# A change to a kernel

A Trainium2 kernel in raw Bass for eight cores. Each change is traced through the code before it is run; then its result is given, and at the end why.

## The inputs

The reference program's inputs, by name, type and shape, before any split over the cores:

~~~text
L0_attn_hidden_states: float32 [1, 8192, 2048]
L0_attn_Wq: float32 [2048, 2048]
L0_attn_Wk: float32 [2048, 2048]
L0_attn_Wv: float32 [2048, 2048]
L0_attn_Wo: float32 [2048, 2048]
L0_attn_bo: float32 [2048]
L0_ffn_w1: float32 [5632, 2048]
L0_ffn_w2: float32 [5632, 2048]
L0_ffn_w3: float32 [2048, 5632]
~~~

## The kernel

This version passes the check below. Parts that the changes do not touch are left out, as marked.

~~~python
import numpy as np
import ml_dtypes
from collections import namedtuple
import concourse.bass as bass
import concourse.mybir as mybir
from concourse.bass_utils import run_bass_kernel_spmd
F32 = mybir.dt.float32
BF16 = mybir.dt.bfloat16
I16 = mybir.dt.int16
AF = mybir.ActivationFunctionType
ALU = mybir.AluOpType
AX = mybir.AxisListType
BF16NP = ml_dtypes.bfloat16
NCORES = 8
T = 1024
S = 8192
D = 2048
FF = 5632
NFC = 44
NDC = 16
NPAIR = 15
NBLK = 14
CSH = 20.0
NEG = -1.0e9
EPS_LN = 1.0e-5
EPS_Q = 1.0e-8
LAG = 3
NABS2 = 14
SWAP = [i ^ 16 for i in range(32)]
Step = namedtuple("Step", "n p qc kt o masked run i last")
Group = namedtuple("Group", "kind p part index")
def plan():
    steps, runs, base = [], [], []
    def add_run(p, qc, kts):
        r = len(runs)
        for i, kt in enumerate(kts):
            d = kt - (qc * 4 if p == 15 else 4 + qc * 4)
            diag = 0 <= d < 4 and not (p == 15 and kt >= 8)
            steps.append(Step(len(steps), p, qc, kt, d * 128 if diag else 0, diag,
                              r, i, i == len(kts) - 1))
        runs.append((p, qc, len(steps) - 1))
# ... lines 42 to 55 left out
    def add_groups(items):
        out = []
        for kind, p, part in items:
            out.append(Group(kind, p, part, len(groups)))
            groups.append(out[-1])
        return out
    before = add_groups([("v", 0, 0), ("k", 0, 0), ("q", 0, 0), ("v", 0, 1),
                         ("k", 0, 1), ("q", 15, 0), ("kg", -2, 0), ("vg", -2, 0)])
# ... lines 64 to 76 left out
    for p in range(NPAIR):
# ... lines 78 to 83 left out
        cum = [round(total * sum(w[:i + 1]) / sum(w)) for i in range(len(ns))]
        for i, n in enumerate(ns):
            lo = cum[i - 1] if i else 0
            share.append((lo, cum[i]))
            for g in slot[p]:
                k = 16 * (slot[p].index(g) + 1)
                if lo < k <= cum[i]:
                    done.setdefault(n, []).append(g)
    back, na = {}, 0
    for p in range(NPAIR):
        at = []
        if p == 0:
            at += [(0, "stat", 0), (3, "norm", 0), (4, "stat", 1), (6, "norm", 1),
                   (7, "stat", 2), (9, "norm", 2), (10, "stat", 3), (12, "norm", 3)]
            at += [(16, "stat", 4), (19, "norm", 4), (20, "stat", 5), (22, "norm", 5),
                   (23, "stat", 6), (24, "norm", 6), (25, "stat", 7), (27, "norm", 7)]
        elif p < 13:
            t = 4 * p + 4
            at += [(12, "stat", t), (15, "norm", t), (16, "stat", t + 1),
                   (18, "norm", t + 1), (20, "stat", t + 2), (22, "norm", t + 2),
                   (24, "stat", t + 3), (26, "norm", t + 3)]
        if p:
            for i in ((1, 4, 7, 10) if p < 14 else (1, 4, 7, 10, 14, 18)):
                if na < NFC + NABS2:
                    at.append((i, "abs", na))
                    na += 1
        for i, kind, x in at:
            back.setdefault(base[p] + i, []).append((kind, x))
    assert na == NFC + NABS2
    return steps, runs, base, before, slot, share, done, back
STEPS, RUNS, BASE, BEFORE, SLOT, SHARE, DONE, BACK = plan()
NSTEP = len(STEPS)
NITER = NSTEP + LAG + 1
STAGED = [u for n in range(NITER) for u in BACK.get(n, []) if u[0] != "norm"]
PLACE = {u: i for i, u in enumerate(STAGED)}
VALUES = [g for gs in [BEFORE] + SLOT for g in gs if g.kind[0] == "v"]
VSEQ = {g: i for i, g in enumerate(VALUES)}
class Engine:
    def __init__(self):
        self.last = None
class Count:
    def __init__(self, sem, name, table, engine=None):
        self.sem, self.name, self.table, self.engine = sem, name, table, engine
        self.n = 0
    def up(self, step=None, by=1):
        self.n += by
        if step is not None:
            self.table[self.name, step] = self.n
        if self.engine is not None:
            self.engine.last = (self.sem, self.n)
        return self.sem, by
    def at(self, step):
        if "complete" in self.table:
            return self.sem, self.table[self.name, step]
        return self.sem, 1
def build_nc(table):
    nc = bass.Bass(target_bir_lowering=False, dynamic_dma_scratch_size=8192)
    d_xhal = nc.dram_tensor("x_hal", [1536, D], F32, kind="ExternalInput")
    d_xg = nc.dram_tensor("x_glob", [S, D], F32, kind="ExternalInput")
    d_wq = nc.dram_tensor("wq_t", [16, 128, D], F32, kind="ExternalInput")
    d_wk = nc.dram_tensor("wk_t", [16, 128, D], F32, kind="ExternalInput")
    d_wv = nc.dram_tensor("wv_t", [16, 128, D], F32, kind="ExternalInput")
    d_wo = nc.dram_tensor("wo_t", [16, 128, D], F32, kind="ExternalInput")
    d_bo = nc.dram_tensor("bo_bc", [128, D], F32, kind="ExternalInput")
    d_w1 = nc.dram_tensor("w1_t", [NFC, 128, D], F32, kind="ExternalInput")
    d_w2 = nc.dram_tensor("w2_t", [NFC, 128, D], F32, kind="ExternalInput")
    d_w3 = nc.dram_tensor("w3_t", [NFC, 128, D], F32, kind="ExternalInput")
    d_cl = nc.dram_tensor("cos_loc", [128, 1536], BF16, kind="ExternalInput")
    d_sl = nc.dram_tensor("sin_loc", [128, 1536], BF16, kind="ExternalInput")
    d_cg = nc.dram_tensor("cos_glob", [128, S], BF16, kind="ExternalInput")
    d_sg = nc.dram_tensor("sin_glob", [128, S], BF16, kind="ExternalInput")
    d_msk = nc.dram_tensor("triangle", [128, 256], BF16, kind="ExternalInput")
    d_bl = nc.dram_tensor("bias_loc", [128, 24], F32, kind="ExternalInput")
    d_bg = nc.dram_tensor("bias_glob", [128, 128], F32, kind="ExternalInput")
    d_id = nc.dram_tensor("identb", [128, 128], BF16, kind="ExternalInput")
    d_y = nc.dram_tensor("y", [T, D], F32, kind="ExternalOutput")
    d_r1 = nc.dram_tensor("r1", [T, D], F32, kind="Internal")
    from contextlib import ExitStack
    es = ExitStack()
    with es:
        E = es.enter_context
        AB = E(nc.sbuf_tensor("AB", [128, 45056], BF16))
        XA = E(nc.sbuf_tensor("XA", [128, 24576], BF16))
        MID = E(nc.sbuf_tensor("MID", [128, 16384], BF16))
        WQS = E(nc.sbuf_tensor("WQS", [128, 8192], BF16))
        XS = E(nc.sbuf_tensor("XS", [128, 2048], F32))
        AUX = E(nc.sbuf_tensor("AUX", [128, 7168], BF16))
        EXT = E(nc.sbuf_tensor("EXT", [128, 3072], BF16))
        BIA = E(nc.sbuf_tensor("BIA", [128, 152], F32))
        IDE = E(nc.sbuf_tensor("IDE", [128, 128], BF16))
        TRI = E(nc.sbuf_tensor("TRI", [128, 256], BF16))
        ONB = E(nc.sbuf_tensor("ONB", [128, 64], BF16))
        STT = E(nc.sbuf_tensor("STT", [128, 16], F32))
        SM = E(nc.sbuf_tensor("SM", [128, 32], F32))
        BNL = E(nc.sbuf_tensor("BNL", [128, 48], F32))
        AS = E(nc.sbuf_tensor("AS", [128, 88], F32))
        AB32 = AB.bitcast(F32)
        XA32 = XA.bitcast(F32)
        MID32 = MID.bitcast(F32)
        WQS32 = WQS.bitcast(F32)
        AUX32 = AUX.bitcast(F32)
        EXT32 = EXT.bitcast(F32)
        attn = lambda p, qc: AB[:, p * 1024 + qc * 512:p * 1024 + qc * 512 + 512]
        attn_fm = lambda p: AB[:, p * 1024:(p + 1) * 1024]
        KG = lambda kt: AB[:, 16384 + kt * 128:16384 + (kt + 1) * 128]
        KGB = lambda kt: AB[:, 16384 + kt * 128:16384 + kt * 128 + 512]
        VG = lambda kt: AB[:, 24576 + kt * 128:24576 + (kt + 1) * 128]
        VGB = lambda kt: AB[:, 24576 + kt * 128:24576 + kt * 128 + 512].rearrange(
            "p (k c) -> p k c", k=4)
        GAO = lambda qc: AB32[:, 16384 + qc * 1024:16384 + qc * 1024 + 512]
        GAD = lambda qc: AB32[:, 16384 + qc * 1024 + 512:16384 + qc * 1024 + 1024]
        xg = lambda dc: AB[:, 36864 + dc * 512:36864 + (dc + 1) * 512]
        xg3 = AB[:, 36864:45056].rearrange("p (d t) -> p d t", d=16)
        xln = lambda dc, c0, c1: XA[:, dc * 1536 + c0:dc * 1536 + c1]
        xa3 = XA[:, 0:24576].rearrange("p (d t) -> p d t", d=16)
        QL = lambda p, c0, c1: MID[:, p % 2 * 1024 + c0:p % 2 * 1024 + c1]
        QGL = lambda c0, c1: EXT[:, c0:c1]
        KL = lambda p, c0, c1: MID[:, 2048 + p % 2 * 1536 + c0:2048 + p % 2 * 1536 + c1]
        VT = lambda g: MID[:, 5120 + VSEQ[g] % 2 * 512:5632 + VSEQ[g] % 2 * 512]
        VL = lambda p, kt: MID[:, 7168 + p % 2 * 1536 + kt * 128:7296 + p % 2 * 1536 + kt * 128]
        VLB = lambda p, third: MID[:, 7168 + p % 2 * 1536 + third * 512:
                                   7680 + p % 2 * 1536 + third * 512].rearrange(
                                       "p (k c) -> p k c", k=4)
        EX = lambda n: MID[:, 10240 + n % 4 * 1024:11264 + n % 4 * 1024]
        EX3 = lambda n: EX(n).rearrange("p (h q) -> p h q", h=2)
        XLT = MID[:, 14336:16384]
        WQ, WK, WV = WQS[:, 0:2048], WQS[:, 2048:4096], WQS[:, 4096:6144]
        WKG, WVG = WQS[:, 6144:8192], AB[:, 14336:16384]
        WQG = AB[:, 4096:6144]
        CG, SG = EXT[:, 1024:1536], EXT[:, 1536:2048]
        T1, T2 = MID[:, 6144:6656], MID[:, 6656:7168]
        REC = EXT32[:, 1024:1536]
        CL = lambda c0, c1: AUX[:, 4096 + c0:4096 + c1]
        SL = lambda c0, c1: AUX[:, 5632 + c0:5632 + c1]
        TRI3 = TRI[:].rearrange("p (h q) -> p h q", h=2)
        stage = [XS[:, 0:2048], AUX32[:, 0:2048]]
        pstage = stage + [AB32[:, 3072:5120], AB32[:, 5120:7168]]
        PXLT = [XLT, AB[:, 32768:34816]]
        bl_c = lambda qc, kt: BIA[:, qc * 12 + kt:qc * 12 + kt + 1]
        bg_c = lambda qc, kt: BIA[:, 24 + qc * 64 + kt:25 + qc * 64 + kt]
        bnl = lambda pp: BNL[:, pp * 24:(pp + 1) * 24]
        EPSC, EPS8 = STT[:, 0:1], STT[:, 1:2]
        RG = lambda m: STT[:, 2 + m:3 + m]
        ASR = lambda m: STT[:, 5 + m:6 + m]
        GL = lambda m: STT[:, 8 + m:9 + m]
        S4 = lambda pp, i: SM[:, pp * 16 + i:pp * 16 + i + 1]
        ONE = EXT32[:, 1024:1152]
        def wo_t(i):
            if i < 12:
                return XA[:, i * 2048:(i + 1) * 2048]
            return AB[:, 36864 + (i - 12) * 2048:36864 + (i - 11) * 2048]
        BOBC = AUX32[:, 0:2048]
        APJ = lambda par: AB32[:, 8192 + par * 2048:10240 + par * 2048]
        X4 = lambda par: AB32[:, 12288 + par * 2048:14336 + par * 2048]
        XN = AB[:, 32768:34816]
        JUNK4 = AB[:, 34816:36864]
        mid3 = MID.rearrange("p (d t) -> p d t", d=16)
        xln2 = lambda dc, c0, c1: MID[:, dc * 1024 + c0:dc * 1024 + c1]
        hid = lambda j: AB[:, j * 1024:(j + 1) * 1024]
        WST = lambda k: XS[:, 0:2048] if k == 0 else XA32[:, (k - 1) * 2048:k * 2048]
        AW = lambda k: XA32[:, 6144 + k * 2048:8192 + k * 2048]
        QI = lambda k: (AUX[:, 4096:6144] if k == 0 else AUX[:, 0:2048]).bitcast(I16)
        w12q = lambda n: WQS[:, n % 4 * 2048:(n % 4 + 1) * 2048]
        W3S = lambda k: XS[:, 0:2048] if k == 0 else AUX32[:, 0:2048]
        W3Q = lambda k: XA[:, 12288 + k * 2048:14336 + k * 2048]
        W3Q2 = lambda k: WQS[:, k * 2048:(k + 1) * 2048]
        W3R = lambda j: XA[:, j * 512:(j + 1) * 512]
        TMPO = AUX32[:, 3072:3584]
        BST = XA32[:, 11264:11456]
        def acc3(tc, c):
            if c < 2:
                return MID32[:, tc * 1024 + c * 512:tc * 1024 + (c + 1) * 512]
            return WQS32[:, tc * 512:(tc + 1) * 512]
        pSA = E(nc.psum_tensor("pSA", [128, 1024], F32))
        pSB = E(nc.psum_tensor("pSB", [128, 1024], F32))
        pAV = E(nc.psum_tensor("pAV", [128, 512], F32))
        pDN = E(nc.psum_tensor("pDN", [128, 512], F32))
        pG = E(nc.psum_tensor("pG", [128, 512], F32))
        pT = E(nc.psum_tensor("pT", [128, 1024], BF16))
# ... lines 263 to 265 left out
        pS3 = [pSA.rearrange("p (h q) -> p h q", h=2), pSB.rearrange("p (h q) -> p h q", h=2)]
        pF = [pG[:], pT32[:]]
        banks = [pSA[:, 0:512], pSA[:, 512:1024], pSB[:, 0:512], pSB[:, 512:1024],
                 pAV[:], pDN[:], pG[:], pT32[:]]
        def sem(name):
            return E(nc.semaphore(name))
        ET, EV, EA = Engine(), Engine(), Engine()
# ... lines 273 to 275 left out
        dcount = lambda name: Count(sem(name), name, table)
        t_prj, t_sc, t_av = tcount("t_prj"), tcount("t_sc"), tcount("t_av")
        t_gam, t_tr, t_wo, t_up, t_dn = (tcount("t_gam"), tcount("t_tr"), tcount("t_wo"),
                                         tcount("t_up"), tcount("t_dn"))
        v_ln, v_rope, v_abs, v_msk = (vcount("v_ln"), vcount("v_rope"), vcount("v_abs"),
                                      vcount("v_msk"))
        v_nrm, v_gam, v_tr, v_wo = (vcount("v_nrm"), vcount("v_gam"), vcount("v_tr"),
                                    vcount("v_wo"))
        v_r1, v_xn, v_q, v_hid = vcount("v_r1"), vcount("v_xn"), vcount("v_q"), vcount("v_hid")
        v_acc, v_out = vcount("v_acc"), vcount("v_out")
        a_ln, a_exp, a_val, a_den = (acount("a_ln"), acount("a_exp"), acount("a_val"),
                                     acount("a_den"))
        a_gam, a_wo, a_sig, a_out = (acount("a_gam"), acount("a_wo"), acount("a_sig"),
# ... lines 289 to 305 left out
        def kt0(g):
            return (g.p + 2) * 4
        def run_ended(n):
            return [(r, p, qc) for r, (p, qc, e) in enumerate(RUNS) if e + LAG == n]
        def turned(g):
            return m_vg.at(g.p) if len(g.kind) == 2 else m_v[g.part].at(g.p)
# ... lines 312 to 315 left out
        def wbuf(n):
            return 0 if n < 4 else n % 4
        def wprev(n):
            if n in (5, 6, 7):
                return None
            return n - 1 if n < 5 else n - 4
        up_order = [(n, 0) for n in range(4)] + [(n, 1) for n in range(4)]
# ... lines 323 to 326 left out
        up_at = {g: i for i, g in enumerate(up_order)}
        def up_bank(g):
            return banks[up_at[g] % 8]
        def beside(n):
            if n < 4:
                return []
            if n < NFC:
                k = n - 4
                lo, hi = [min(NFC, NABS2 + (30 * x + 33) // 34) for x in (k, k + 1)]
                return [(1, j) for j in range(lo, hi)]
            k = n - NFC
            lo, hi = [min(NFC, (44 * x + 38) // 39) for x in (k, k + 1)]
            return [(2, j) for j in range(lo, hi)]
        summed = [a for n in range(2 * NFC) for a in beside(n)]
        aplace = {a: i for i, a in enumerate(summed)}
        abs_after = {}
        for n_ in range(2 * NFC):
            for a_ in beside(n_):
                abs_after[a_] = n_
        assert summed == [(1, j) for j in range(NABS2, NFC)] + [(2, j) for j in range(NFC)]
        units = []
        for c in range(3):
            for u in range(11):
                units.append((c, u))
                if c == 1 and u % 2 == 1 and u < 11:
                    units.append((3, u // 2))
                if c == 2 and u < 6:
                    units.append((3, 5 + u))
        place = {cu: i for i, cu in enumerate(units)}
        @block.tensor
        def _(t):
            def product(g, dc):
                kind, p, part = g.kind, g.p, g.part
                if dc == 0:
                    if g.index >= 2:
                        h = before_of[g.index - 2]
                        t.wait_ge(*(a_val.at(h) if h.kind[0] == "v" else v_rope.at(("raw", h))))
                    if kind == "kg" and p >= 0:
                        t.wait_ge(*m_g.at(4 * p + 3))
                    if kind in ("kg", "vg") and p == -2:
                        t.wait_ge(*l_wg["qkv".index(kind[0])].at(0))
                    elif kind == "q" and p == 15:
                        t.wait_ge(*l_wg[0].at(0))
                    elif len(kind) == 1:
                        t.wait_ge(*l_wqkv["qkv".index(kind)].at(p))
                if kind == "q":
                    w = WQG if p == 15 else WQ
                    x = xln(dc, 512 + part * 512, 1024 + part * 512)
                elif len(kind) == 1:
                    w = WK if kind == "k" else WV
                    x = xln(dc, part * 512, part * 512 + 512)
                else:
                    w = WKG if kind == "kg" else WVG
                    x = xg(dc) if p >= 0 else xln(dc, 1536 + p * 512, 2048 + p * 512)
                i = t.matmul(pF[g.index % 2], w[:, dc * 128:(dc + 1) * 128], x,
                             start=(dc == 0), stop=(dc == NDC - 1))
                if dc == NDC - 1:
                    i.then_inc(*t_prj.up(g))
            def scores(s):
                n, p, kt = s.n, s.p, s.kt
                if n >= 2:
                    t.wait_ge(*a_exp.at(n - 2))
                if s.i == 0:
                    t.wait_ge(*v_rope.at(("out", "q", p, s.qc)))
                if kt % 4 == 0 or s.i == 0:
                    if p < 15:
                        t.wait_ge(*v_rope.at(("out", "k", p, kt // 4)))
                    else:
                        t.wait_ge(*v_rope.at(("out", "kg", kt // 4 - 2, 0)))
                k = KG(kt) if p == 15 else KL(p, kt * 128, kt * 128 + 128)
                c0, c1 = s.qc * 512 + s.o, s.qc * 512 + 512
                q = QGL(c0, c1) if p == 15 else QL(p, c0, c1)
                for h in range(2):
# ... lines 400 to 403 left out
            def values(s):
# ... lines 405 to 422 left out
                i.then_inc(*t_av.up(n))
            before_of = [g for g in BEFORE] + [g for gs in SLOT for g in gs]
            t.wait_ge(*l_c.at("all"))
            for i, g in enumerate(BEFORE):
                if i in (0, 2):
                    t.wait_ge(*m_l[0].at(4 * (i // 2) + 2))
# ... lines 429 to 433 left out
            for p in range(NPAIR):
                for n in range(BASE[p], BASE[p + 1]):
# ... lines 436 to 438 left out
                    for k in range(*SHARE[n]):
                        product(SLOT[p][k // 16], k % 16)
            for n in range(NSTEP - LAG, NSTEP):
                values(STEPS[n])
            t.wait_ge(*v_gam.at(("sum", 0)))
            t.matmul(pG[:, 0:1], ONE, ASR(0), start=True, stop=True).then_inc(*t_gam.up(0))
            def transposes2(tc):
                for rnd, dst in ((0, pG16), (1, pT)):
                    t.wait_ge(*v_xn.at(tc))
                    if tc:
                        t.wait_ge(*v_tr.at(("f", tc - 1, rnd)))
                    for k in range(8):
                        i = t.transpose(dst[:, k * 128:(k + 1) * 128],
                                        XN[:, (rnd * 8 + k) * 128:(rnd * 8 + k + 1) * 128],
                                        IDE[:])
                    i.then_inc(*t_tr.up(("f", tc, rnd)))
# ... lines 455 to 471 left out
            def consumed(i):
                n, th = up_order[i]
                if n == "gamma":
                    return a_gam.at(th)
                return a_sig.at((n, th)) if n < NFC else v_hid.at((n, th))
# ... lines 477 to 504 left out
                                t.wait_ge(*consumed(last_up[tc]))
                            elif j == 0:
                                t.wait_ge(*(a_out.at(("acc", c - 1, tc)) if tc % 2
                                            else v_acc.at((c - 1, tc))))
                            if c == 0 and tc == 0 and j >= 40:
                                t.wait_ge(*v_hid.at((j + NFC, 1)))
                            i = t.matmul(banks[tc],
                                         hid(j)[:, tc * 128:(tc + 1) * 128],
                                         q[:, jj * 512:(jj + 1) * 512],
                                         start=(j == 0), stop=(j == 43))
                            if j == 43:
                                i.then_inc(*t_dn.up((c, tc)))
                            elif jj == 3 and tc == 7:
                                i.then_inc(*t_dn.up(("unit", c, u)))
            for tc in range(8):
                t.wait_ge(*(a_out.at(("acc", 2, tc)) if tc % 2 else v_acc.at((2, tc))))
                for j in range(NFC):
                    if tc == 0 and j % 4 == 0:
                        t.wait_ge(*v_q.at(("w3", 3, j // 4)))
                    i = t.matmul(banks[tc], hid(j)[:, tc * 128:(tc + 1) * 128],
                                 W3R(j), start=(j == 0), stop=(j == 43))
                i.then_inc(*t_dn.up((3, tc)))
        @block.vector
        def _(v):
            def stat(src, pp, key):
                for c in range(4):
                    i = v.bn_stats(bnl(pp)[:, c * 6:(c + 1) * 6], src[:, c * 512:(c + 1) * 512])
                i.then_inc(*v_ln.up())
                v.wait_ge(*EV.last)
                v.bn_aggr(SM[:, pp * 16:pp * 16 + 2], bnl(pp)).then_inc(
                    *v_ln.up(("var",) + key))
            def norm(src, pp, dst, key):
                v.wait_ge(*a_ln.at(("rstd",) + key))
                v.tensor_scalar(dst, src, S4(pp, 0), S4(pp, 3), ALU.subtract,
                                ALU.mult).then_inc(*v_ln.up(("xlt",) + key))
            def rope(g):
                v.wait_ge(*t_prj.at(g))
                if g.kind == "kg" and g.p >= 0:
                    v.wait_ge(*l_cg.at(g.p))
                    cos, sin = CG, SG
                else:
                    c0 = {"q": 512 + g.part * 512, "k": g.part * 512,
                          "kg": 1536 + g.p * 512}[g.kind]
                    cos, sin = CL(c0, c0 + 512), SL(c0, c0 + 512)
                if g.kind == "kg":
                    dst = KGB(kt0(g))
                elif g.kind == "k":
                    dst = KL(g.p, g.part * 512, g.part * 512 + 512)
                else:
                    dst = (QGL if g.p == 15 else lambda a, b: QL(g.p, a, b))(
                        g.part * 512, g.part * 512 + 512)
                src = pF[g.index % 2]
                v.wait_ge(*EV.last)
                v.tensor_tensor(T2, src, sin, ALU.mult).then_inc(*v_rope.up())
                v.tensor_tensor(T1, src, cos, ALU.mult).then_inc(*v_rope.up(("raw", g)))
                v.wait_ge(*EV.last)
                v.stream_shuffle(T2, T2, SWAP).then_inc(*v_rope.up())
                v.wait_ge(*EV.last)
                v.tensor_tensor(dst, T1, T2, ALU.add).then_inc(
                    *v_rope.up(("out", g.kind, g.p, g.part)))
            def absum(src, col, ready, key):
                v.wait_ge(*ready)
                v.tensor_reduce(AS[:, col:col + 1], src, AX.X, ALU.add,
                                apply_absolute_value=True).then_inc(*v_abs.up(key))
            def abs_total(m):
                c0 = 44 if m == 1 else 0
                v.wait_ge(*EV.last)
                v.tensor_reduce(ASR(m), AS[:, c0:c0 + 44], AX.X,
                                ALU.add).then_inc(*v_gam.up(("sum", m)))
            def mask(s):
                x = EX3(s.n)[:, :, s.o:s.o + 128]
                v.wait_ge(*a_exp.at(s.n))
                v.tensor_tensor(x, x, TRI3, ALU.mult).then_inc(*v_msk.up(s.n))
            def leave(r, p, qc):
                n = RUNS[r][2]
                if p < 15:
                    v.wait_ge(*a_den.at(r))
                    v.tensor_tensor(attn(p, qc), pAV[:], REC, ALU.mult).then_inc(*v_nrm.up(r))
                    return
                v.wait_ge(*t_av.at(n))
                if r == first_run[qc]:
                    v.tensor_copy(GAO(qc), pAV[:]).then_inc(*v_nrm.up())
                    v.tensor_copy(GAD(qc), pDN[:]).then_inc(*v_nrm.up(r))
                else:
                    v.wait_ge(*EV.last)
                    v.tensor_tensor(GAO(qc), GAO(qc), pAV[:], ALU.add).then_inc(*v_nrm.up())
                    v.tensor_tensor(GAD(qc), GAD(qc), pDN[:], ALU.add).then_inc(*v_nrm.up(r))
            v.memset(ONB[:], 1.0).then_inc(*v_gam.up())
            v.memset(EPSC, EPS_LN).then_inc(*v_gam.up())
            v.memset(EPS8, EPS_Q).then_inc(*v_gam.up("ones"))
            v.wait_ge(*l_c.at("all"))
            for tt in range(12):
                v.wait_ge(*l_p[tt % 4].at(tt))
                stat(pstage[tt % 4], tt % 2, ("l", tt))
                if tt >= 2:
                    v.wait_ge(*m_l[tt % 2].at(tt - 2))
                norm(pstage[tt % 4], tt % 2, PXLT[tt % 2], ("l", tt))
                if 7 <= tt:
                    g = [h for h in BEFORE if h.kind[0] != "v"][tt - 7:tt - 6]
                    for h in g:
                        rope(h)
            for n in range(NITER):
                if 0 < n <= NSTEP and STEPS[n - 1].masked:
                    mask(STEPS[n - 1])
                for g in DONE.get(n - 1, []):
                    if g.kind[0] != "v":
                        rope(g)
                for kind, x in BACK.get(n, []):
                    if kind == "abs":
                        q = PLACE[kind, x]
                        absum(stage[q % 2], x, l_s[q % 2].at(q), x)
                    elif kind == "stat":
                        q = PLACE[kind, x]
                        v.wait_ge(*l_s[q % 2].at(q))
                        stat(stage[q % 2], x % 2, ("g", x))
                    else:
                        q = PLACE["stat", x]
                        v.wait_ge(*(m_g.at(x - 1) if x else m_l[0].at(10)))
                        norm(stage[q % 2], x % 2, XLT, ("g", x))
                for r, p, qc in run_ended(n):
                    leave(r, p, qc)
            for qc in range(2):
                v.wait_ge(*a_den.at(("g", qc)))
                v.tensor_tensor(attn(15, qc), GAO(qc), REC, ALU.mult).then_inc(
                    *v_nrm.up("all" if qc else ("g", 0)))
            v.wait_ge(*EV.last)
            v.memset(ONE, 1.0).then_inc(*v_gam.up())
            abs_total(0)
            def quantise(src, m, tmp, dst, key, free):
                v.wait_ge(*EV.last)
                v.tensor_scalar(tmp, src, RG(m), -1.0, ALU.mult,
                                ALU.max).then_inc(*v_q.up(("staged", key)))
                if free is not None:
                    v.wait_ge(*free)
                v.wait_ge(*EV.last)
                v.tensor_scalar(dst, tmp, 1.0, None, ALU.min).then_inc(*v_q.up(key))
            def quant12(n):
                v.wait_ge(*l_w12[wbuf(n)].at(n))
                if n in (0, NFC):
                    v.wait_ge(*a_gam.at(n // NFC))
                quantise(WST(wbuf(n)), n // NFC, QI(n % 2 if n >= 4 else 0), w12q(n), n,
                         t_up.at((n - 4, 1)) if n >= 4 else None)
            def ap_tile(tc):
                pp = tc % 2
# ... lines 649 to 658 left out
                v.wait_ge(*EV.last)
                v.tensor_scalar(S4(pp, 5), S4(pp, 4), -1.0 / D, None,
                                ALU.mult).then_inc(*v_wo.up(("mean", tc)))
            def r1_tile(tc):
                pp = tc % 2
                v.wait_ge(*a_wo.at(("rstd", tc)))
                v.wait_ge(*EV.last)
                v.tensor_scalar(S4(pp, 9), S4(pp, 5), S4(pp, 8), None,
                                ALU.mult).then_inc(*v_r1.up(("shift", tc)))
                v.wait_ge(*a_wo.at(("x", tc)))
# ... lines 669 to 671 left out
                v.wait_ge(*EV.last)
                v.tensor_scalar(S4(pp, 11), S4(pp, 10), -1.0 / D, None,
                                ALU.mult).then_inc(*v_r1.up(("mean", tc)))
            def xn_tile(tc):
                pp = tc % 2
                v.wait_ge(*a_wo.at(("rstd2", tc)))
                v.wait_ge(*EV.last)
                if tc:
                    v.wait_ge(*t_tr.at(("f", tc - 1, 1)))
                v.tensor_scalar(XN, X4(pp), S4(pp, 11), S4(pp, 14), ALU.add,
                                ALU.mult).then_inc(*v_xn.up(tc))
            def xln2_tile(tc):
                for rnd, src in ((0, pG16), (1, pT)):
                    v.wait_ge(*t_tr.at(("f", tc, rnd)))
                    v.wait_ge(*EV.last)
                    v.tensor_copy(mid3[:, rnd * 8:(rnd + 1) * 8, tc * 128:(tc + 1) * 128],
                                  src[:]).then_inc(*v_tr.up(("f", tc, rnd)))
            v.wait_ge(*l_bo.at("all"))
            for tc in range(8):
# ... lines 691 to 698 left out
            def hidden(n, th):
                h = hid(n - NFC)[:, th * 512:(th + 1) * 512]
                v.wait_ge(*t_up.at((n, th)))
                v.wait_ge(*a_sig.at((n - NFC, th)))
                v.tensor_tensor(h, up_bank((n, th)), h, ALU.mult).then_inc(*v_hid.up((n, th)))
            def quant3(i):
# ... lines 705 to 708 left out
                if c == 3:
                    dst, free = XA[:, u * 2048:(u + 1) * 2048], None
                    if u == 6:
                        free = t_dn.at((1, 7))
                elif c < 2:
                    k = c * 11 + u
                    dst = W3Q(k % 4)
                    free = None
                    if k >= 4:
                        pc, pu = divmod(k - 4, 11)
                        free = t_dn.at(("unit", pc, pu) if pu < 10 else (pc, 7))
                else:
                    dst = W3Q2(u % 4)
                    free = t_dn.at(("unit", c, u - 4)) if u >= 4 else None
                    if u == 0:
                        free = t_up.at((2 * NFC - 1, 1))
# ... lines 725 to 761 left out
                               acc3(tc, c)).then_inc(*v_out.up())
            for tc in range(8):
                pp = tc % 2
                v.wait_ge(*t_dn.at((3, tc)))
                v.wait_ge(*EV.last)
                v.bn_stats(BST[:, tc * 24 + 18:tc * 24 + 24],
                           banks[tc][:]).then_inc(*v_out.up())
                v.wait_ge(*EV.last)
                v.bn_aggr(SM[:, pp * 16:pp * 16 + 2],
                          BST[:, tc * 24:(tc + 1) * 24]).then_inc(*v_out.up(("var", tc)))
                v.wait_ge(*a_out.at(tc))
                v.wait_ge(*EV.last)
                for c in range(4):
                    src = acc3(tc, c) if c < 3 else banks[tc][:]
                    v.tensor_scalar(acc3(tc, min(c, 2)) if c < 3 else TMPO,
                                    src, S4(pp, 0), S4(pp, 3), ALU.subtract,
                                    ALU.mult).then_inc(*v_out.up())
                v.wait_ge(*l_r1[pp].at(tc))
                for c in range(4):
                    v.wait_ge(*EV.last)
                    o = W3S(pp)[:, c * 512:(c + 1) * 512]
                    v.tensor_tensor(o, o, acc3(tc, c) if c < 3 else TMPO,
                                    ALU.add).then_inc(*v_out.up(("out", tc, c)))
        @block.scalar
        def _(a):
            def rstd(pp, key):
                a.wait_ge(*v_ln.at(("var",) + key))
                a.activation(S4(pp, 2), S4(pp, 1), AF.Ln, bias=EPSC).then_inc(*a_ln.up())
                a.wait_ge(*EA.last)
                a.activation(S4(pp, 3), S4(pp, 2), AF.Exp,
                             scale=-0.5).then_inc(*a_ln.up(("rstd",) + key))
            def value(g):
                a.wait_ge(*t_prj.at(g))
                if VSEQ[g] >= 2:
                    a.wait_ge(*turned(VALUES[VSEQ[g] - 2]))
                a.activation(VT(g), pF[g.index % 2], AF.Copy).then_inc(*a_val.up(g))
            def inverse(den, key):
                if EA.last is not None:
                    a.wait_ge(*EA.last)
                a.activation(REC, den, AF.Ln).then_inc(*a_den.up())
                a.wait_ge(*EA.last)
                a.activation(REC, REC, AF.Exp, scale=-1.0).then_inc(*a_den.up(key))
            a.wait_ge(*l_c.at("all"))
            a.wait_ge(*v_gam.at("ones"))
            for tt in range(12):
                rstd(tt % 2, ("l", tt))
                if tt in (7, 8):
                    value(VALUES[tt - 7])
            value(VALUES[2])
            before = None
            for n in range(NITER):
                if n < NSTEP:
                    s = STEPS[n]
                    a.wait_ge(*t_sc.at(n))
                    if n >= 4:
                        a.wait_ge(*t_av.at(n - 4))
                    a.activation(EX3(n)[:, :, s.o:512], pS3[n % 2][:, :, s.o:512], AF.Exp,
                                 bias=(bg_c if s.p == 15 else bl_c)(s.qc, s.kt),
                                 scale=0.125).then_inc(*a_exp.up(n))
                for r, p, qc in run_ended(n):
                    if p < 15:
                        a.wait_ge(*t_av.at(RUNS[r][2]))
                        if before is not None:
                            a.wait_ge(*v_nrm.at(before))
                        inverse(pDN[:], r)
                        before = r
                for g in DONE.get(n - 1, []):
                    if g.kind[0] == "v":
                        value(g)
                for kind, x in BACK.get(n - 1, []):
                    if kind == "stat":
                        rstd(x % 2, ("g", x))
            for qc in range(2):
                a.wait_ge(*v_nrm.at(len(RUNS) - 1))
                if qc:
                    a.wait_ge(*v_nrm.at(("g", 0)))
                inverse(GAD(qc), ("g", qc))
            def gamma(m, src):
                a.wait_ge(*t_gam.at(m))
                a.wait_ge(*EA.last)
                a.activation(GL(m), src, AF.Ln, scale=1.0 / (float(FF) * D),
                             bias=EPS8).then_inc(*a_gam.up())
                a.wait_ge(*EA.last)
                a.activation(RG(m), GL(m), AF.Exp, scale=-1.0).then_inc(*a_gam.up(m))
            gamma(0, pG[:, 0:1])
            for tc in range(8):
                pp = tc % 2
                a.wait_ge(*v_wo.at(("mean", tc)))
                a.wait_ge(*EA.last)
                a.activation(JUNK4, APJ(pp), AF.Square, bias=S4(pp, 5),
                             accum_out=S4(pp, 6)).then_inc(*a_wo.up())
                a.wait_ge(*EA.last)
                a.activation(S4(pp, 7), S4(pp, 6), AF.Ln, bias=EPSC,
                             scale=1.0 / D).then_inc(*a_wo.up())
                a.wait_ge(*EA.last)
                a.activation(S4(pp, 8), S4(pp, 7), AF.Exp,
                             scale=-0.5).then_inc(*a_wo.up(("rstd", tc)))
                a.wait_ge(*l_x4[pp].at(tc))
                a.wait_ge(*v_r1.at(("shift", tc)))
                a.activation(X4(pp), X4(pp), AF.Identity,
                             bias=S4(pp, 9)).then_inc(*a_wo.up(("x", tc)))
                a.wait_ge(*v_r1.at(("mean", tc)))
                a.wait_ge(*EA.last)
                a.activation(JUNK4, X4(pp), AF.Square, bias=S4(pp, 11),
                             accum_out=S4(pp, 12)).then_inc(*a_wo.up())
                a.wait_ge(*EA.last)
# ... lines 868 to 884 left out
            for c in range(3):
                for tc in range(1, 8, 2):
                    a.wait_ge(*t_dn.at((c, 7 if c == 2 else tc)))
                    a.wait_ge(*EA.last)
                    a.activation(acc3(tc, c), banks[tc][:],
                                 AF.Copy).then_inc(*a_out.up(("acc", c, tc)))
            for tc in range(8):
                pp = tc % 2
# ... lines 893 to 900 left out
        def _(g):
            srcs = (d_wq, d_wk, d_wv)
            def pair_weight(k, p):
                g.dma_start((WQ, WK, WV)[k], srcs[k].ap()[p, :, :]).then_inc(
                    *l_wqkv[k].up(p, 16))
# ... lines 906 to 909 left out
            for p in range(NPAIR):
                for h in SLOT[p]:
                    if h.kind == "kg" and h.p == 0:
                        for dst, src in ((CG, d_cg), (SG, d_sg)):
                            g.dma_start(dst, src.ap()[:, 1024:1536]).then_inc(
                                *l_cg.up(0, 16))
                    if h.p == p and len(h.kind) == 1 and p < 14:
                        g.wait_ge(*t_prj.at(h))
                        pair_weight("qkv".index(h.kind), p + 1)
                    if h.kind == "kg" and 0 <= h.p < NBLK - 1:
                        g.wait_ge(*v_rope.at(("out", "kg", h.p, 0)))
                        c0 = 1024 + (h.p + 1) * 512
                        for dst, src in ((CG, d_cg), (SG, d_sg)):
                            g.dma_start(dst, src.ap()[:, c0:c0 + 512]).then_inc(
                                *l_cg.up(h.p + 1, 16))
                    if h.kind == "vg" and h.p == NBLK - 1:
                        g.wait_ge(*t_prj.at(h))
                        for i in range(12, 16):
                            g.dma_start(wo_t(i), d_wo.ap()[i, :, :]).then_inc(
                                *l_wo.up(None, 16))
            g.wait_ge(*t_prj.at(SLOT[14][-1]))
            for i in range(12):
                g.dma_start(wo_t(i), d_wo.ap()[i, :, :]).then_inc(
                    *l_wo.up("all" if i == 11 else None, 16))
        @block.sync
        def _(y):
            def pload(tt):
                y.dma_start(pstage[tt % 4], d_xhal.ap()[tt * 128:(tt + 1) * 128, :]).then_inc(
                    *l_p[tt % 4].up(tt, 16))
            def sload(q):
                if q >= len(STAGED):
                    return
                kind, x = STAGED[q]
                if kind == "stat":
                    src = d_xg.ap()[1024 + x * 128:1152 + x * 128, :]
                else:
                    src = (d_w2 if x >= NFC else d_w1).ap()[x % NFC, :, :]
                y.dma_start(stage[q % 2], src).then_inc(*l_s[q % 2].up(q, 16))
            def turn_values(h):
                y.wait_ge(*a_val.at(h))
                if len(h.kind) == 2:
                    y.dma_start_transpose(VGB(kt0(h)), VT(h)).then_inc(*m_vg.up(h.p, 16))
                    return
                if h.p >= 2:
                    last = [e for p, qc, e in RUNS if p == h.p - 2 and qc == 1][0]
                    y.wait_ge(*t_av.at(last))
                y.dma_start_transpose(VLB(h.p, h.part), VT(h)).then_inc(
                    *m_v[h.part].up(h.p, 16))
            y.dma_start(pstage[0], d_xhal.ap()[0:128, :]).then_inc(*l_p[0].up(0, 16))
            for dst, src in ((BIA[:, 0:24], d_bl.ap()), (BIA[:, 24:152], d_bg.ap()),
                             (IDE[:], d_id.ap()), (TRI[:], d_msk.ap()),
                             (CL(0, 1536), d_cl.ap()), (SL(0, 1536), d_sl.ap())):
                y.dma_start(dst, src).then_inc(*l_c.up("all", 16))
            for tt in range(1, 4):
                pload(tt)
            for tt in range(12):
                y.wait_ge(*v_ln.at(("xlt", "l", tt)))
                y.dma_start_transpose(xa3[:, :, tt * 128:(tt + 1) * 128],
                                      PXLT[tt % 2]).then_inc(*m_l[tt % 2].up(tt, 16))
                if tt < 8:
                    pload(tt + 4)
                elif tt < 10:
                    sload(tt - 8)
                if tt in (8, 9):
                    turn_values(VALUES[tt - 8])
            turn_values(VALUES[2])
            for n in range(NITER):
                for h in DONE.get(n - 1, []):
                    if h.kind[0] == "v":
                        turn_values(h)
                for kind, x in BACK.get(n, []):
                    if kind == "norm":
                        if x % 4 == 0 and x:
                            y.wait_ge(*t_prj.at([h for h in SLOT[x // 4 - 1] if h.kind == "vg"
                                                 and h.p == x // 4 - 1][0]))
                        y.wait_ge(*v_ln.at(("xlt", "g", x)))
# ... lines 986 to 997 left out
            def wload12(n):
                if n and wprev(n) is not None:
                    y.wait_ge(*v_q.at(("staged", wprev(n))))
                y.dma_start(WST(wbuf(n)), (d_w2 if n >= NFC else d_w1).ap()[n % NFC, :, :]
                            ).then_inc(*l_w12[wbuf(n)].up(n, 16))
            def aload(a):
                m, j = summed[a]
                if a >= 3:
                    y.wait_ge(*v_abs.at(("up",) + summed[a - 3]))
                y.dma_start(AW(a % 3), (d_w3 if m == 2 else d_w2).ap()[j, :, :]).then_inc(
                    *l_aw[a % 3].up(a, 16))
# ... lines 1009 to 1028 left out
            def wload3(i):
                c, u = units[i]
                if i >= 2:
                    y.wait_ge(*v_q.at(("staged", ("w3",) + units[i - 2])))
                elif i == 0:
                    y.wait_ge(*v_q.at(("staged", 84)))
                else:
                    y.wait_ge(*v_q.at(87))
                y.dma_start(
                    W3S(i % 2).rearrange("p (j c) -> p j c", j=4),
                    d_w3.ap()[u * 4:(u + 1) * 4, :, c * 512:(c + 1) * 512].rearrange(
                        "j p c -> p j c")).then_inc(*l_w3[i % 2].up((c, u), 16))
# ... lines 1041 to 1064 left out
ORDER = np.concatenate([np.arange(0, 16), np.arange(32, 48),
                        np.arange(16, 32), np.arange(48, 64)])
def _rope_tables(pos):
    inv = 1.0 / (10000.0 ** (np.arange(0, 64, 2, dtype=np.float64) / 64.0))
    ang = pos[None, :].astype(np.float64) * inv[:, None]
    ang64 = np.concatenate([ang, ang], 0)[ORDER]
    c = np.cos(ang64)
    s = np.sin(ang64) * np.where(ORDER < 32, 1.0, -1.0)[:, None]
    c = np.concatenate([c, c], 0).astype(np.float32)
    s = np.concatenate([s, s], 0).astype(np.float32)
    return c.astype(BF16NP), s.astype(BF16NP)
def kernel(L0_attn_hidden_states, L0_attn_Wq, L0_attn_Wk, L0_attn_Wv,
# ... lines 1077 to 1087 left out
    def qkv_tiles(W):
        t = W.reshape(16, 128, 16, 128).transpose(0, 3, 2, 1)
        return np.ascontiguousarray(t).reshape(16, 128, 2048)
    rows = (np.arange(32)[:, None] * 64 + ORDER[None, :]).reshape(-1)
    wq_t = qkv_tiles(Wq[rows])
    wk_t = qkv_tiles(Wk[rows])
# ... lines 1094 to 1096 left out
    def ffn_tiles(w):
        t = w.reshape(44, 128, 16, 128).transpose(0, 3, 2, 1)
        return np.ascontiguousarray(t).reshape(44, 128, 2048)
# ... lines 1100 to 1102 left out
    r = np.arange(128)
    tri = (r[:, None] <= r[None, :])
    triangle = np.concatenate([tri, tri], 1).astype(BF16NP)
    identb = np.eye(128, dtype=BF16NP)
# ... lines 1107 to 1146 left out
    y = np.concatenate([res.results[c]["y"] for c in range(NCORES)], 0)
    return y[None].astype(np.float32)
~~~

## The check

Each version is built for the chip and then run in the instruction-level simulator with its race detector on. The run must end, and the outputs must be finite and agree with the reference within bounds. A version can fail by a data race, a semaphore race, a deadlock, NaN or inf, wrong values, a read of memory that it has not written, or a refusal by the build. The simulator fills memory that was never written with NaN and refuses most reads of bytes that still belong to an earlier tile.

## Change 1, to the kernel above

~~~diff
--- before.py
+++ after.py
@@ -117,6 +117,7 @@
 STAGED = [u for n in range(NITER) for u in BACK.get(n, []) if u[0] != "norm"]
 PLACE = {u: i for i, u in enumerate(STAGED)}
 VALUES = [g for gs in [BEFORE] + SLOT for g in gs if g.kind[0] == "v"]
+ROPED = [g for gs in [BEFORE] + SLOT for g in gs if g.kind[0] != "v"]
 VSEQ = {g: i for i, g in enumerate(VALUES)}
 class Engine:
     def __init__(self):
@@ -168,7 +169,7 @@
         WQS = E(nc.sbuf_tensor("WQS", [128, 8192], BF16))
         XS = E(nc.sbuf_tensor("XS", [128, 2048], F32))
         AUX = E(nc.sbuf_tensor("AUX", [128, 7168], BF16))
-        EXT = E(nc.sbuf_tensor("EXT", [128, 3072], BF16))
+        EXT = E(nc.sbuf_tensor("EXT", [128, 3584], BF16))
         BIA = E(nc.sbuf_tensor("BIA", [128, 152], F32))
         IDE = E(nc.sbuf_tensor("IDE", [128, 128], BF16))
         TRI = E(nc.sbuf_tensor("TRI", [128, 256], BF16))
@@ -213,6 +214,7 @@
         CG, SG = EXT[:, 1024:1536], EXT[:, 1536:2048]
         T1, T2 = MID[:, 6144:6656], MID[:, 6656:7168]
         REC = EXT32[:, 1024:1536]
+        RAW = EXT[:, 3072:3584]
         CL = lambda c0, c1: AUX[:, 4096 + c0:4096 + c1]
         SL = lambda c0, c1: AUX[:, 5632 + c0:5632 + c1]
         TRI3 = TRI[:].rearrange("p (h q) -> p h q", h=2)
@@ -360,7 +362,7 @@
                 if dc == 0:
                     if g.index >= 2:
                         h = before_of[g.index - 2]
-                        t.wait_ge(*(a_val.at(h) if h.kind[0] == "v" else v_rope.at(("raw", h))))
+                        t.wait_ge(*a_val.at(h))
                     if kind == "kg" and p >= 0:
                         t.wait_ge(*m_g.at(4 * p + 3))
                     if kind in ("kg", "vg") and p == -2:
@@ -538,7 +540,7 @@
                 v.tensor_scalar(dst, src, S4(pp, 0), S4(pp, 3), ALU.subtract,
                                 ALU.mult).then_inc(*v_ln.up(("xlt",) + key))
             def rope(g):
-                v.wait_ge(*t_prj.at(g))
+                v.wait_ge(*a_val.at(g))
                 if g.kind == "kg" and g.p >= 0:
                     v.wait_ge(*l_cg.at(g.p))
                     cos, sin = CG, SG
@@ -553,7 +555,7 @@
                 else:
                     dst = (QGL if g.p == 15 else lambda a, b: QL(g.p, a, b))(
                         g.part * 512, g.part * 512 + 512)
-                src = pF[g.index % 2]
+                src = RAW
                 v.wait_ge(*EV.last)
                 v.tensor_tensor(T2, src, sin, ALU.mult).then_inc(*v_rope.up())
                 v.tensor_tensor(T1, src, cos, ALU.mult).then_inc(*v_rope.up(("raw", g)))
@@ -795,6 +797,11 @@
                 if VSEQ[g] >= 2:
                     a.wait_ge(*turned(VALUES[VSEQ[g] - 2]))
                 a.activation(VT(g), pF[g.index % 2], AF.Copy).then_inc(*a_val.up(g))
+            def raw(g, prior):
+                a.wait_ge(*t_prj.at(g))
+                if prior is not None:
+                    a.wait_ge(*v_rope.at(("raw", prior)))
+                a.activation(RAW, pF[g.index % 2], AF.Copy).then_inc(*a_val.up(g))
             def inverse(den, key):
                 if EA.last is not None:
                     a.wait_ge(*EA.last)
@@ -807,6 +814,8 @@
                 rstd(tt % 2, ("l", tt))
                 if tt in (7, 8):
                     value(VALUES[tt - 7])
+                if tt >= 7:
+                    raw(ROPED[tt - 7], ROPED[tt - 8] if tt > 7 else None)
             value(VALUES[2])
             before = None
             for n in range(NITER):
@@ -825,9 +834,11 @@
                             a.wait_ge(*v_nrm.at(before))
                         inverse(pDN[:], r)
                         before = r
-                for g in DONE.get(n - 1, []):
+                for g in DONE.get(n, []):
                     if g.kind[0] == "v":
                         value(g)
+                    else:
+                        raw(g, ROPED[ROPED.index(g) - 1])
                 for kind, x in BACK.get(n - 1, []):
                     if kind == "stat":
                         rstd(x % 2, ("g", x))
~~~

### Trace

1. Hunks in order.
- `ROPED`: module list of all groups whose kind does not start with "v", BEFORE first and then the slots.
- `EXT` grows from 3072 to 3584 bf16 columns.
- `RAW = EXT[:, 3072:3584]`, one 512-column bf16 buffer.
- `product`: the bank-reuse wait becomes `a_val.at(h)` for every kind.
- `rope`: its opening wait goes from `t_prj` to `a_val`, and its source from `pF[g.index % 2]` to `RAW`.
- Scalar: new `raw(g, prior)` copies pF into RAW and raises `a_val`.
- Scalar prologue: `raw(ROPED[tt - 7], ...)` for tt 7 to 11.
- Scalar main loop: `DONE.get(n - 1)` becomes `DONE.get(n)`, with a `raw` branch.

2. Does the larger EXT fit? Bytes per partition: AB 90112, XA 49152, MID 32768, WQS 16384, XS 8192, AUX 14336 sum to 210944. EXT 7168 gives 218112. BIA 608, IDE 256, TRI 512, ONB 128, STT 64, SM 128, BNL 192 and AS 352 add 2240: 220352. With `dynamic_dma_scratch_size=8192` the total is 228544. The Trainium skill's SBUF page gives 224 KiB active, 229376 bytes. Some hundreds of bytes remain, so it fits on the printed allocations.

3. Does RAW overlap anything? `REC = EXT32[:, 1024:1536]` is bf16 columns 2048 to 3071; ONE lies inside REC; CG and SG end at 2048; QGL takes 0 to 1023. RAW starts at 3072 and has no other name on it.

4. Are the operands legal? ACT reads fp32 PSUM and writes bf16 SBUF, as `value` does. The vector multiplies now have two bf16 SBUF inputs on all 128 partitions, both starting at partition 0. The output aliases neither input. Legal.

5. Is RAW written before its first read, and protected against overwrite? `rope` opens with `v.wait_ge(*a_val.at(g))`, and `raw(g)` raises that count on the copy itself. Both readers follow: the T2 multiply, then the T1 multiply with `up(("raw", g))`. Since T2 also counts on v_rope, reaching the "raw" value needs both. The next `raw` has `a.wait_ge(*v_rope.at(("raw", prior)))`. With one buffer and `prior` the immediately preceding roped group, write-after-read is closed. Two successive ACT writes are ordered through the same chain.

6. Is the PSUM bank safe? The only reader of pF for a group is now ACT, by `value` or `raw`, each raising a_val. The product at index i waits for a_val of index i-2, which used the same bank. The vector engine no longer touches it there. Later, `t.matmul(pG[:, 0:1], ...)` waits for v_gam, which the vector engine raises after every rope (each behind a_val) and after a_den waits that follow ACT's last `value`.

7. Prologue by hand. BEFORE indices: v00=0, k00=1, q00=2, v01=3, k01=4, q15=5, kg-2=6, vg-2=7. ROPED begins k00, q00, k01, q15, kg-2: five entries for tt 7 to 11.
- tt=7: rstd(7), value(v00), raw(k00). Both products need no bank wait.
- tt=8: rstd(8), value(v01), raw(q00). Product 2 needs a_val(v00) and product 3 needs a_val(k00), both issued at tt=7. raw(q00) needs rope(k00), which the vector engine does at its tt=7.
- tt=9: raw(k01), product 4 needs a_val(q00), and its prior rope(q00) ran at vector tt=8.
- tt=10: raw(q15), product 5 needs a_val(v01).
- tt=11: raw(kg-2), product 6 needs a_val(k01); then value(vg-2), product 7 needs a_val(q15), and `turned(v00)` is issued by sync at tt=8.

At tt=8 ACT waits for products reading tiles 4 to 7. Does that hold up tile 7? Its rstd preceded on ACT, its norm precedes rope(k00) on the vector engine, and sync transposes it before waiting for xlt 8. No cycle.

8. Main loop: is there a cycle between the engines? The tensor engine's iteration n ends with its share of products. Lines 436 to 438, and part of `values`, are left out, so where scores and values sit is not shown in full. ACT(n): exp(n), inverse, then raw/value of `DONE.get(n)`, then rstd of `BACK.get(n - 1)`. Vector(n): mask(n-1), rope of `DONE.get(n - 1)`, BACK(n), leave(n).
- Suppose the first score of a new pair, n=BASE[p], waited for v_rope "out" of a group finished at BASE[p]-1. That rope would be in vector(n) and wait for a_val from ACT(n-1). With the old n-1 placement it would sit behind exp(n), which needs scores(n): the shift to `DONE.get(n)` avoids that loop.
- raw of a group done at n waits for its prior's rope, in vector(n) or earlier if the prior finished before n. Ahead of it in vector(n) is only mask(n-1), with exp(n-1) already issued, and in earlier iterations BACK(n-1), whose norm needs an rstd from ACT(n-1) or earlier, and leave(n-1), whose inverse, for p < 15, is in ACT(n-1).
- leave(n) waits for a_den, which ACT(n) issues before raw.

9. The tightest place is p=0: stat 7 at 23 and norm 7 at 24. rstd for it is in ACT(24), after raw of DONE[24]. Vector(24) does rope of DONE[23] before the norm, so raw's prior is satisfied. Could two roped groups finish in step 24, the second then waiting on vector(25) behind that norm? Each group takes 16 products, and two ends in one step would need at least 17 products in that share. The share weights are partly left out in `plan`; with some ten groups spread over the steps of a pair, such a share is implausible.

10. Does the earlier `value` break the VT ring? It still waits for `turned(VALUES[VSEQ[g] - 2])`; that group ended at an earlier step n', and sync turns it at n'+1 ≤ n, having waited only on norms of vector(n') or earlier. For n'=24 that is ACT(24)'s rstd, before ACT(25). No cycle.

11. Loop ends and counts. A first slot group takes kg-2 as prior, so `ROPED.index(g) - 1` is 4, not negative. Every DONE step is below NITER. a_val has one incrementing engine in program order, so its waits are monotone. `EA.last` now also covers raw, which only adds an order for later ACT reads.

12. Values: q and k are rounded to bf16 before rotation. T1, T2, the tables and the result were bf16 already, so one more rounding of that size should stay within bounds.

13. Weighing: no fault met. The riskiest new access is ACT's overwrite of RAW, closed by `a.wait_ge(*v_rope.at(("raw", prior)))`; the riskiest order is ACT waiting inside iteration n, closed by rope of n-1 running ahead of BACK and leave on the vector engine. Residual doubt is the unseen share schedule and the small SBUF margin. The forecast is a pass.

Verdict before the run: it passes the check (chance of passing: 88 in 100).

### Result

The version passed the check. It also gave the right result on a Trainium2 chip.

## Why change 1 passed

A near version deadlocked:

~~~text
DeadlockException: Deadlock detected!
simulate(): machine quiescent with 5 timeline(s) still parked — deadlock:
  Core 0: ACT waits for PE, PE waits for ACT.
  Core 0: ACT is stuck at I-15633 (EventSemaphore, just before kernel.py:827): t_sc (Sem101) is 11 and must be >= 12. PE I-384 (Matmult, kernel.py:402) would add 1, but comes 5 instructions after I-379, where PE is stuck; 412 more instructions would add to it.
  Core 0: PE is stuck at I-379 (EventSemaphore, just before kernel.py:383): a_val (Sem124) is 12 and must be >= 13. ACT I-15638 (Activation, kernel.py:804) would add 1, but comes 5 instructions after I-15633, where ACT is stuck; 141 more instructions would add to it.
[cut]
~~~

From that version to this one:

~~~diff
--- before.py
+++ after.py
@@ -609,5 +609,5 @@
                 if 0 < n <= NSTEP and STEPS[n - 1].masked:
                     mask(STEPS[n - 1])
-                for g in DONE.get(n - 2, []):
+                for g in DONE.get(n - 1, []):
                     if g.kind[0] != "v":
                         rope(g)
@@ -835,5 +835,5 @@
                         inverse(pDN[:], r)
                         before = r
-                for g in DONE.get(n - 1, []):
+                for g in DONE.get(n, []):
                     if g.kind[0] == "v":
                         value(g)
~~~

The place most likely to break is the wait cycle through bank reuse. `product` at index i now needs `a_val` of index i-2, and that count comes from ACT, whose iteration first waits `t_sc` for its own `exp`. `for g in DONE.get(n, []):` keeps it right: a group finished in step n is copied in ACT iteration n, where `exp(n)` is the last `exp` ahead of it, and PE has already issued its scores.

The near version used `DONE.get(n - 1, [])` there. Its message shows the cycle: ACT sits at `t_sc` 11, needing 12, so at the wait for `exp(11)`. PE sits at `a_val` 12, needing 13, with the score matmul that raises `t_sc` 5 instructions later. ACT's copy raising `a_val` comes 5 instructions after its own stuck wait.

BEFORE supplies eight `a_val` counts, so the 13th belongs to index 12 and the blocked product is index 14. The rule comes from the code and the message: a PE wait must not need an ACT copy queued behind an `exp` whose scores follow that wait.

In the kernel before the change, the vector engine released the bank of a group roped in iteration n behind no `exp` later than `exp(n-1)`. The other hunk moves `rope` from two steps back to one, so `raw`'s wait on a prior that ended in step n-1 stays behind `mask(n-1)`; a prior that ends in step n itself is roped in iteration n+1, behind `mask(n)`. That edge alone was not run.

The trace in hindsight. Step 8 decided it: it saw that copying at `DONE.get(n - 1, [])` would "sit behind exp(n), which needs scores(n)". It named the score's `v_rope` wait as the closing edge; the near run closed the loop at the product's `a_val` wait, which step 8 did not trace in the main loop.

Step 9 is likely false: "such a share is implausible". ACT had finished iteration 10, so index 12 ended in step 10 or later, yet PE had reached index 14 before `scores(11)`. From the last product of 12 through the first of 14 is 18 products, so step 10 likely held two group ends. This rests partly on left-out lines; step 9 was a guess there too. Step 9 also misnames its tile: `plan` puts stat 6 at 23 and norm 6 at 24, while tile 7 has its stat at 25 and its norm at 27. Step 10's "having waited only on norms" is too strong, since the printed sync code also waits on `t_prj` and, in `turn_values`, on `a_val` and `t_av`.

The pass settles step 24, the small SBUF margin and the extra rounding for the check.

To carry over. When PSUM evacuation moves to an engine whose loop also waits for the same producer's next result, check that each bank-release count is raised before that wait, including steps where the producer finishes two groups and starts a third.
